# A change to a kernel

A Trainium2 kernel in raw Bass. Each change is traced through the code before it is run; then its result is given, and at the end why.

## The inputs

From the reference program:

~~~python
kernel_name = 'mk_lm_tower_d1_tok_ids1024_r4_3a3f6a'
~~~

The reference program's inputs, by name, type and shape:

~~~text
x: int32 [4, 512]
L0_tok_W: float32 [50257, 256]
L0_attn_Wq: float32 [256, 256]
L0_attn_bq: float32 [256]
L0_attn_Wk: float32 [256, 256]
L0_attn_bk: float32 [256]
L0_attn_Wv: float32 [256, 256]
L0_attn_bv: float32 [256]
L0_attn_Wo: float32 [256, 256]
L0_attn_bo: float32 [256]
L0_ffn_W_qkv: float32 [256, 768]
L0_ffn_b_qkv: float32 [768]
L0_ffn_W_gate: float32 [256, 8]
L0_ffn_b_gate: float32 [8]
L0_ffn_W_experts: float32 [8, 256, 256]
L0_ffn_b_experts: float32 [8, 256]
~~~

## The kernel

This version passes the check below. Parts that the changes do not touch are left out, as marked.

~~~python
from contextlib import ExitStack
import numpy as np
import concourse.bass as bass
from concourse import mybir
F32 = mybir.dt.float32
BF16 = mybir.dt.bfloat16
I32 = mybir.dt.int32
U32 = mybir.dt.uint32
ALU = mybir.AluOpType
ACT = mybir.ActivationFunctionType
AX = mybir.AxisListType
P = 128
B = 4
T = 512
NT = T // P
D = 256
NC = D // P
H = 16
HD = D // H
G = 4
GH = H // G
E = 8
TOP_K = 2
PARTS = 3
K_OF_Q = (3, 2, 1)
NB = sum(K_OF_Q)
SHIFT_ROW = NB * HD
KROWS = SHIFT_ROW + 2
VW = 32
VSTRIDE = 20
VCOLS = (H - 1) * VSTRIDE + VW
# ... lines 32 to 34 left out
SCALE = float(HD) ** -0.5
TWO_ONES = float(np.array([0x3F803F80], np.uint32).view(np.float32)[0])
LOCAL, FULL = 0, 1
LEAD = (7, 6)
TILES = (2, 4)
MAXIMA = (3, 4)
BANKS = (2, 4)
PV_LAG = (2, 1)
WARM = 11
START_ROWS, START_SHIFT = 21, 27
STAGES = ((LOCAL, 0), (LOCAL, 1), (LOCAL, 2), (FULL, 0), (LOCAL, 3), (FULL, 1), (FULL, 2), (FULL, 3))
LAST = len(STAGES) - 1
STAGE = {kb: s for s, kb in enumerate(STAGES)}
START = -1
# ... lines 49 to 70 stand in the diff
    return b * per_batch + k
def summed_before(per_stage):
    return [sum(per_stage[STAGES[i][0]] for i in range(s)) for s in range(len(STAGES) + 1)]
# ... lines 74 to 79 stand in the diff
        return (0, P) if w == 0 else (P, 3 * P)
    return (w % 2) * 2 * P, (w % 2 + 1) * 2 * P
def maxima_up_to(s, k):
    return MAXIMA_BEFORE[s] + (k + 1 if STAGES[s][0] == FULL else k + 1 + k // 2 + 1)
def maxima_up_to_row(r):
    s = next(i for i in range(len(STAGES)) if ROWS_BEFORE[i] <= r < ROWS_BEFORE[i + 1])
    return maxima_up_to(s, r - ROWS_BEFORE[s])
def rows_beside(s, u):
    kind = STAGES[s][0]
    head = u + LEAD[kind]
    if head < H:
# ... lines 91 to 93 left out
    after = STAGES[s + 1][0]
    first, end = (-(-TILES[after] * LEAD[after] * (head - H + j) // LEAD[kind]) for j in (0, 1))
    return [(s + 1, k) for k in range(first, end)]
def first_rows(t):
    k = 2 * (t - START_ROWS)
    return [(0, i) for i in (k, k + 1) if 0 <= k < LEAD[LOCAL] * TILES[LOCAL]]
def units_times_v(s, u):
    units = []
    if u == 0 and s > 0:
        units.append((s - 1, UNITS - 1))
    if PV_LAG[STAGES[s][0]] <= u < UNITS:
        units.append((s, u - PV_LAG[STAGES[s][0]]))
    return units
def shift_turned(s, u):
    if u % 4 == 2 and (u < 12 or s < LAST):
        return G * s + u // 4 + 1
    return None
def shift_half(s, u):
    return 1 if u == 14 and FULL in (STAGES[s][0], STAGES[min(s + 1, LAST)][0]) else STAGES[s][0]
def output_turned(s, u):
    kind = STAGES[s][0]
    if u == 1 and s > 0:
        return G * s - 1
    if u % 4 == 2 - kind and u > 4:
        return G * s + u // 4 - 1
    return None
def prep_jobs(what, b, step):
    jobs = []
# ... lines 122 to 131 stand in the diff
            jobs += [("eb", b, j) for j in range(2) if step == EB_STEP[j]]
    if what == "out":
        jobs += [("ao", b, c) for c in range(NC) if step == AO_STEP[c]]
        jobs += [("wo", b, j) for j in range(2) if step == WO_STEP[j]]
    if what == "moe" and step >= 0 and step % MOE_EVERY == 0 and step // MOE_EVERY < EXPERT_JOBS:
        jobs.append(("moe", b, step // MOE_EVERY))
    return jobs
def half_slot_jobs(s, t):
    if s > START and t < 0:
        s, t = s - 1, HALF_SLOTS + t
        if s == START:
            return []
    jobs = [("shift", 0, 0)] if s == START and t == START_SHIFT else []
    if s > START:
        if t % 2 == shift_half(s, t // 2) and shift_turned(s, t // 2) is not None:
            jobs.append(("shift", shift_turned(s, t // 2), 0))
        if t % 2 == 1 and output_turned(s, t // 2) is not None:
            jobs.append(("o", output_turned(s, t // 2), 0))
    for what, b, first in PREPS[s]:
        jobs += prep_jobs(what, b, t - first)
    return [job for job in jobs if job[0] not in READ_LATER] + [job for job in jobs if job[0] in READ_LATER]
def all_jobs():
    jobs = []
    for s in range(START, len(STAGES)):
        jobs += [job for t in range(HALF_SLOTS) for job in half_slot_jobs(s, t)]
    return jobs + [("o", G * len(STAGES) - 1, 0)]
JOBS = all_jobs()
JOB = {job: n for n, job in enumerate(JOBS)}
def tower(nc, x, tok_w, wq, bq, wk, bk, wv, bv, wo, bo, wqkv, bqkv, wg, bg, wexp, bexp, out):
    with ExitStack() as ctx:
        def sb(name, shape, dt=F32):
            return ctx.enter_context(nc.sbuf_tensor(name, shape, dt))
        def sem(name):
            return ctx.enter_context(nc.semaphore(name))
        ids = sb("ids", [P, B * NT], I32)
        h = sb("h", [P, B * NT, D])
        xn = sb("xn", [P, NT, D])
        xT_local = sb("xT_local", [P, NC, T])
        xT_full = [sb(f"xT_full{k}", [P, NC, T]) for k in (0, 1)]
        AOT = xT_local
        w_q = sb("w_q", [P, NC, D])
# ... lines 173 to 180 stand in the diff
        o_bias = sb("o_bias", [P, D])
        gate_bias = sb("gate_bias", [P, E])
        exp_bias = sb("exp_bias", [E, D])
        parts = sb("parts", [P, 4, PARTS, T], BF16)
        rest = sb("rest", [P, 2, T])
        QS = [sb(f"QS{k}", [P, H, T], BF16) for k in (0, 1)]
        KS = [sb(f"KS{k}", [P, H, T], BF16) for k in (0, 1)]
        VS = [sb(f"VS{k}", [P, NT, VCOLS]) for k in range(3)]
        prob = sb("prob", [P, 2, GH, T])
        prob_local = prob[:, :, :, :].rearrange("p s i (a w) -> p s a i w", a=2)
        OT = sb("OT", [P, T])
        AO = sb("AO", [P, NT, D])
        AF = sb("AF", [P, NT, D])
        neg_max = [sb(f"neg_max{k}", [P, NT, H]) for k in (0, 1)]
# ... lines 195 to 209 left out
        logit = sb("logit", [P, NT, E])
        neg_top = sb("neg_top", [P, NT])
        gexp = sb("gexp", [P, NT, E])
        gden = sb("gden", [P, NT])
        grec = sb("grec", [P, NT])
        above = sb("above", [P, NT, E, E])
        equal = sb("equal", [P, NT, E, E])
        combT = sb("combT", [E, T])
        before = sb("before", [P, E, E])
        rank = sb("rank", [P, NT, E])
        comb = [sb(f"comb{k}", [P, NT, E]) for k in (0, 1)]
        SC = [ctx.enter_context(nc.psum_tensor(f"SC{i}", [P, T], F32)) for i in (0, 1)]
        ST = [ctx.enter_context(nc.psum_tensor(f"ST{i}", [P, T], F32)) for i in range(3)]
        OB = ctx.enter_context(nc.psum_tensor("OB", [P, T], F32))
        R = [ctx.enter_context(nc.psum_tensor(f"R{i}", [P, T], F32)) for i in (0, 1)]
        scratch = [nc.dram_tensor(f"scratch{s}", [4, HD, PARTS, 8, T], BF16).ap() for s in range(len(STAGES))]
# ... lines 226 to 228 left out
        s_w2 = sem("other_weights_loaded")
# ... lines 230 to 239 left out
        s_xT = sem("xT")
# ... lines 241 to 245 left out
        s_v_ps = sem("v_in_psum")
        s_v = sem("v")
# ... lines 248 to 253 left out
        s_shT_ps = sem("shift_turned")
        s_shT = sem("shiftT")
        s_shrow = sem("shift_rows")
# ... lines 257 to 259 left out
        s_pv = sem("unit_times_v")
        s_OT = sem("OT")
        s_OT_ps = sem("OT_turned")
        s_rden = sem("reciprocals")
        s_norm = sem("group_normalised")
        s_hb = sem("bo_added")
        s_ao_ps = sem("AO_turned")
# ... lines 267 to 273 stand in the diff
        s_comb_ps = sem("comb_turned")
        s_combT = sem("combT")
        s_eb_ps = sem("expert_bias_in_psum")
        s_yb = sem("biases_added")
        s_moe_ps = sem("experts_in_psum")
        s_moe = sem("expert_added")
        s_yadd = sem("attention_added")
# ... lines 281 to 286 left out
        def bank_of(job):
            return R[JOB[job] % 2]
        def xT_of(p):
            kind, b = STAGES[p]
            return xT_local if kind == LOCAL else xT_full[b % 2]
        @block.sync
        def _(sp):
            sp.dma_start(ids[:, :], x).then_inc(s_ids, 16)
            for dst, src in ((w_q, wq), (w_k, wk), (w_v, wv)):
                sp.dma_start(dst[:, :, :], src.rearrange("(c p) n -> p c n", p=P)).then_inc(s_w, 16)
            for j, src in enumerate((bq, bk)):
                for c in range(NC):
                    sp.dma_start(qk_bias[LOCAL][:, j, c:c + 1], src[c * P:(c + 1) * P].unsqueeze(1)).then_inc(s_w, 16)
            for dst, src in ((v_bias[LOCAL], bv), (o_bias, bo)):
# ... lines 301 to 308 stand in the diff
            for j in range(2):
                for c in range(NC):
                    sp.dma_start(qk_bias[FULL][:, j, c:c + 1], bqkv[j * D + c * P:j * D + (c + 1) * P].unsqueeze(1))\
                        .then_inc(s_w2, 16)
            sp.dma_start(v_bias[FULL][:, :], bqkv[2 * D:3 * D].rearrange("(a n) -> a n", a=1).to_broadcast([P, D]))\
                .then_inc(s_w2, 16)
            sp.dma_start(gate_bias[:, :], bg.rearrange("(a n) -> a n", a=1).to_broadcast([P, E])).then_inc(s_w2, 16)
            sp.dma_start(exp_bias[:, :], bexp).then_inc(s_w2, 16)
            def write_parts(p, m):
                for i in (2 * m, 2 * m + 1):
                    for a, s_part in enumerate((s_part1, s_part2, s_part3)):
                        sp.wait_ge(s_part, at(p, 4, i + 1))
                        sp.dma_start(scratch[p][i, :, a].rearrange("r n t -> n r t"), parts[:, i, a, :])\
                            .then_inc(s_written[m], 16)
            def stack(p, m, a, of_k, written):
                sp.wait_ge(s_written[m], 32 * PARTS * written)
                if p >= 2:
                    per = BANKS[STAGES[p - 2][0]]
                    sp.wait_ge(s_st_ps, SCORES_BEFORE[p - 2] + per * 2 * NT * (m + 1))
                heads, n = slice(8 * m, 8 * (m + 1)), K_OF_Q[a]
                rows = slice(HD * sum(K_OF_Q[:a]), HD * sum(K_OF_Q[:a + 1]))
                part = scratch[p][2 * m + of_k].rearrange("r a n t -> r a (n t)")
                src = part[:, 0:n] if of_k else part[:, a:a + 1].to_broadcast([HD, n, 8 * T])
                sp.dma_start((QS, KS)[of_k][p % 2][rows, heads, :].rearrange("r n t -> r (n t)"), src)\
                    .then_inc(s_stacked[p % 2][m], 16)
            def shift_rows(group):
                s, g = group // G, group % G
                sp.wait_ge(s_shT, group + 1)
                for j in range(2):
                    sp.dma_start(QS[s % 2][SHIFT_ROW + j:SHIFT_ROW + j + 1, g * GH:(g + 1) * GH, :],
                                 shiftT[j * GH:(j + 1) * GH, :]).then_inc(s_shrow, 16)
            out_v = out.rearrange("b (w p) d -> b p w d", p=P)
            def write_out(b):
                sp.wait_ge(s_yadd, at(b, G, G))
                sp.dma_start(out_v[b], h[:, b * NT:(b + 1) * NT, :]).then_inc(s_out, 16)
            def prep(what, b, step):
                if what in ("local", "full"):
                    p = STAGE[(LOCAL, FULL)[what == "full"], b]
# ... lines 347 to 350 left out
            for t in range(HALF_SLOTS):
                if t == START_SHIFT:
                    shift_rows(0)
                for what, b, first in PREPS[START]:
                    prep(what, b, t - first)
                    for m in range(2):
                        if b == 0 and t - first == Q_STEP[2 * m + 1] + 4:
                            for piece in range(STACK_PIECES):
                                stack(0, m, piece // 2, piece % 2, 1)
# ... lines 360 to 371 stand in the diff
                    if s == 4 and u == 8:
                        write_out(0)
                    if s > 5 and u == 4:
                        write_out(s - 5)
            write_out(B - 1)
            for m in range(2):
                sp.wait_ge(s_written[m], 32 * PARTS * len(STAGES))
            sp.wait_ge(s_out, 16 * B)
        @block.gpsimd
        def _(pool):
# ... lines 382 to 401 left out
            pool.affine_select(out=before[:, :, :], in_=before[:, :, :], compare_op=ALU.is_gt, fill=0.0,
                               base=0, pattern=[[1, E], [-1, E]], channel_multiplier=0).then_inc(s_const, 1)
            def inv_std(p):
                pool.wait_ge(s_mv, at(p, 2, 2))
                pool.tensor_tensor(var_eps[:, :], var[:, :], eps[:, :], ALU.add).then_inc(s_eps, 1)
# ... lines 407 to 412 left out
            def add_bo(b):
                pool.wait_ge(s_xn, at(STAGE[LOCAL, b], NT, NT))
                for t in range(NT):
                    pool.tensor_tensor(h[:, b * NT + t, :], h[:, b * NT + t, :], o_bias[:, :], ALU.add)\
                        .then_inc(s_hb, 1)
            def mask(s, u):
                pool.wait_ge(s_prob, SCORES_BEFORE[s] + BANKS[LOCAL] * (u + 1))
# ... lines 420 to 422 left out
            def add_attention(b, g):
                pool.wait_ge(s_norm, G * STAGE[FULL, b] + g + 1)
                pool.wait_ge(s_moe, at(b, NT * E, NT * E))
                columns = slice(g * GH * HD, (g + 1) * GH * HD)
                rows = h[:, b * NT:(b + 1) * NT, columns]
                pool.tensor_tensor(rows, rows, AF[:, :, columns], ALU.add).then_inc(s_yadd, 1)
            def prep(what, b, step):
                if what in ("local", "full"):
                    p = STAGE[(LOCAL, FULL)[what == "full"], b]
# ... lines 432 to 438 left out
            for t in range(HALF_SLOTS):
# ... lines 440 to 445 left out
                for what, b, first in PREPS[START]:
                    prep(what, b, t - first)
                if t == 16:
                    pool.wait_ge(s_w, 16 * QK_LOADS)
            for s in range(len(STAGES)):
                kind, b = STAGES[s]
                for u in range(UNITS):
                    if kind == LOCAL:
                        mask(s, u)
                    for t in (2 * u, 2 * u + 1):
                        for what, c, first in PREPS[s]:
                            prep(what, c, t - first)
                    if s == 4 and 2 <= u < 2 + G:
                        add_attention(0, u - 2)
                    if s >= 5 and output_turned(s, u) is not None:
# ... lines 461 to 465 left out
        def _(act):
            def first_part(p, i):
# ... lines 468 to 471 left out
                act.activation(parts[:, i, 0, :], bank_of(("q", p, i))[:, :], ACT.Identity,
# ... lines 473 to 476 left out
            def copy_x(p, c):
                kind, b = STAGES[p]
                act.wait_ge(s_x_ps, at(p, NC, c + 1))
                if kind == FULL and b >= 2:
                    act.wait_ge(s_moe_ps, at(b - 1, EXPERT_JOBS, 0))
                if kind == LOCAL and b == 3:
                    act.wait_ge(s_wo_ps, at(1, 2, 2))
                elif kind == LOCAL and b > 0:
                    act.wait_ge(s_qk_ps, at(p, 4, 0))
                act.copy(xT_of(p)[:, c, :], bank_of(("x", p, c))[:, :]).then_inc(s_xT, 1)
            def copy_AO(b, c):
                act.wait_ge(s_ao_ps, at(b, NC, c + 1))
                if b in (0, 2):
                    act.wait_ge(s_qk_ps, at(STAGE[LOCAL, b // 2 + 2], 4, 4))
                else:
                    act.wait_ge(s_wo_ps, at(b, 2, 0))
                act.copy(AOT[:, c, :], bank_of(("ao", b, c))[:, :]).then_inc(s_ao, 1)
            def copy_shift(group):
# ... lines 495 to 497 left out
                turned = bank_of(("shift", group, 0))[:, :].bitcast(BF16)
# ... lines 499 to 504 left out
            def exps(s, u, e):
# ... lines 506 to 508 left out
                if e == 0:
                    of_local = kind == LOCAL and not (u < 2 and s > 0 and STAGES[s - 1][0] == FULL)
# ... lines 511 to 515 left out
                if kind == FULL:
                    act.activation(prob[:, u % 2, e, :], src[:, :], ACT.Exp, scale=SCALE).then_inc(s_prob, 1)
                else:
                    w = 2 * P if u % NT < NT - 1 else P
                    act.activation(prob_local[:, u % 2, u // 2 % 2, 2 * e:2 * e + 2, 0:w],
                                   src[:, :].rearrange("p (i w) -> p i w", i=2)[:, :, 0:w],
                                   ACT.Exp, scale=SCALE).then_inc(s_prob, 1)
            def prep(what, b, step):
                if what in ("local", "full"):
                    p = STAGE[(LOCAL, FULL)[what == "full"], b]
                    for c in range(NC):
# ... lines 527 to 533 stand in the diff
                            second_part(p, i)
                    for i in range(4):
                        if step == Q_STEP[i]:
                            first_part(p, i)
                    if what == "full" and step == COMB_STEP:
                        act.wait_ge(s_comb_ps, b + 1)
                        if b > 0:
                            act.wait_ge(s_eb_ps, at(b, 2, 0))
                        act.copy(combT[:, :], bank_of(("comb", b, 0))[0:E, :]).then_inc(s_combT, 1)
                if what == "out":
                    for c in range(NC):
# ... lines 545 to 549 left out
            for t in range(HALF_SLOTS):
                if t == START_SHIFT:
                    copy_shift(0)
                for what, b, first in PREPS[START]:
                    prep(what, b, t - first)
            act.wait_ge(s_w2, 16 * OTHER_LOADS)
            for s in range(len(STAGES)):
                kind, b = STAGES[s]
                for u in range(UNITS):
# ... lines 559 to 561 left out
                    if shift_turned(s, u) is not None and shift_half(s, u) == 0:
                        copy_shift(shift_turned(s, u))
                    for what, c, first in PREPS[s]:
                        prep(what, c, 2 * u - first)
# ... lines 566 to 570 left out
                    if shift_turned(s, u) is not None and shift_half(s, u) == 1:
                        copy_shift(shift_turned(s, u))
                    for what, c, first in PREPS[s]:
                        prep(what, c, 2 * u + 1 - first)
            copy_OT(G * len(STAGES) - 1)
        @block.vector
        def _(dve):
            def row_stats(p, t):
                kind, b = STAGES[p]
                if t == 0 and kind == LOCAL:
# ... lines 581 to 584 left out
            def mean_var(p):
# ... lines 586 to 588 left out
                dve.tensor_tensor(mean[:, :], mean_e, mean_o, ALU.add).then_inc(s_join, 1)
                dve.tensor_tensor(var[:, :], sq_e, sq_o, ALU.add).then_inc(s_join, 1)
                dve.wait_ge(s_join, at(p, 4, 3))
                dve.scalar_tensor_tensor(out=apart[:, :], in0=apart[:, :], scalar=0.25, in1=apart[:, :],
                                         op0=ALU.mult, op1=ALU.mult).then_inc(s_join, 1)
                dve.tensor_scalar(mean[:, :], mean[:, :], 0.5, None, ALU.mult).then_inc(s_mv, 1)
                dve.wait_ge(s_join, at(p, 4, 4))
                dve.scalar_tensor_tensor(out=var[:, :], in0=var[:, :], scalar=1.0 / D, in1=apart[:, :],
                                         op0=ALU.mult, op1=ALU.add).then_inc(s_mv, 1)
            def norm_apply(p, t):
                kind, b = STAGES[p]
                if t == 0:
                    dve.wait_ge(s_rstd, p + 1)
                    if p > 0:
                        dve.wait_ge(s_x_ps, at(p, NC, 0))
                dve.tensor_scalar(xn[:, t, :], h[:, b * NT + t, :], mean[:, t:t + 1], rstd[:, t:t + 1],
                                  ALU.subtract, ALU.mult).then_inc(s_xn, 1)
            def leave_rest(p, i):
                kind = STAGES[p][0]
                dve.wait_ge(s_part1, at(p, 4, i + 1))
                if 4 * p + i >= 2:
                    dve.wait_ge(s_part3, at(p, 4, i - 1))
                dve.scalar_tensor_tensor(out=rest[:, i % 2, :], in0=bank_of(("q", p, i))[:, :],
                                         scalar=qk_bias[kind][:, i % 2, i // 2:i // 2 + 1],
                                         in1=parts[:, i, 0, :], op0=ALU.add, op1=ALU.subtract)\
# ... lines 614 to 627 stand in the diff
                head, i = k // n, k % n
                r = ROWS_BEFORE[s] + k
                own_max, bank = neg_max[s % 2], SC[r % 2]
                dve.wait_ge(s_sc_ps, r + 1)
                if kind == FULL:
                    dve.tensor_reduce(own_max[:, i, head:head + 1], bank[:, :], AX.X, ALU.max,
                                      negate=True).then_inc(s_max, 1)
                elif i == 0:
                    for w in (0, 1):
                        first, last = window_columns(w)
                        dve.tensor_reduce(own_max[:, w, head:head + 1], bank[:, first:last], AX.X, ALU.max,
                                          negate=True).then_inc(s_max, 1)
                else:
                    dve.tensor_reduce(own_max[:, 2:4, head], bank[:, :].rearrange("p (w k) -> p w k", w=2), AX.X,
                                      ALU.max, negate=True).then_inc(s_max, 1)
# ... lines 643 to 653 left out
            def normalise(group):
# ... lines 655 to 657 left out
                o = bank_of(("o", group, 0))[:, :].rearrange("p (t i v) -> p t i v", t=NT, i=GH)
                if group > 0:
                    dve.wait_ge(s_norm, group)
                dve.reciprocal(rden[:, :, :], o[:, :, :, HD]).then_inc(s_rden, 1)
                dve.wait_ge(s_rden, group + 1)
                if kind == FULL and b > 0:
                    dve.wait_ge(s_yadd, at(b - 1, G, g + 1))
                if kind == LOCAL and b > 0:
                    dve.wait_ge(s_ao_ps, at(b - 1, NC, g // 2 + 1))
                dst = (AO, AF)[kind][:, :, g * GH * HD:(g + 1) * GH * HD]
                dve.tensor_tensor(dst.rearrange("p t (i d) -> p t i d", i=GH), o[:, :, :, 0:HD],
                                  rden[:, :, :].unsqueeze(3).to_broadcast([P, NT, GH, HD]), ALU.mult)\
                    .then_inc(s_norm, 1)
            def add_projected(b, j):
                dve.wait_ge(s_hb, at(b, NT, NT))
                dve.wait_ge(s_wo_ps, at(b, 2, j + 1))
                rows = h[:, b * NT + 2 * j:b * NT + 2 * j + 2, :]
                dve.tensor_tensor(rows, bank_of(("wo", b, j))[:, :].rearrange("p (t n) -> p t n", t=2), rows,
                                  ALU.add).then_inc(s_h2, 1)
            def gate_step(b, ins, k):
# ... lines 678 to 710 stand in the diff
                dve.wait_ge(s_eb_ps, at(b, 2, j + 1))
                rows = h[:, b * NT + 2 * j:b * NT + 2 * j + 2, :]
                dve.tensor_tensor(rows, bank_of(("eb", b, j))[:, :].rearrange("p (t n) -> p t n", t=2), rows,
                                  ALU.add).then_inc(s_yb, 1)
            def add_expert(b, n):
                e = n % E
                dve.wait_ge(s_moe_ps, at(b, EXPERT_JOBS, n + 1))
                if n == 0:
                    dve.wait_ge(s_yb, at(b, 2, 2))
                for half in range(2):
                    t = 2 * (n // E) + half
                    if e > 0:
                        dve.wait_ge(s_moe, at(b, NT * E, 2 * n + half - 1))
                    rows = h[:, b * NT + t, :]
                    dve.scalar_tensor_tensor(out=rows, in0=bank_of(("moe", b, n))[:, half * D:(half + 1) * D],
                                             scalar=comb[b % 2][:, t, e:e + 1], in1=rows,
                                             op0=ALU.mult, op1=ALU.add).then_inc(s_moe, 1)
            def prep(what, b, step):
                if what in ("local", "full"):
                    p = STAGE[(LOCAL, FULL)[what == "full"], b]
                    if step in (0, 1):
                        row_stats(p, 2 * step)
                        row_stats(p, 2 * step + 1)
                    if step == 1:
                        mean_var(p)
                    if step in (3, 4):
                        norm_apply(p, 2 * (step - 3))
# ... lines 738 to 745 stand in the diff
                            gate_weights(b, quarter)
                    for j in range(2):
                        if what == "full" and step == EB_STEP[j]:
                            add_biases(b, j)
                if what == "out":
                    for j in range(2):
                        if step == WO_STEP[j]:
                            add_projected(b, j)
            def half_slot(s, t, rows):
                for name, of, i in half_slot_jobs(s, t - 1):
                    if name == "q":
                        leave_rest(of, i)
                    if name == "o":
                        normalise(of)
                    if name == "moe":
                        add_expert(of, i)
                for step in rows:
                    maxima(*step)
                for what, b, first in PREPS[s]:
                    prep(what, b, t - first)
# ... lines 766 to 769 left out
            for v in VS:
# ... lines 771 to 774 left out
            dve.wait_ge(s_w2, 16 * OTHER_LOADS)
# ... lines 776 to 787 left out
        def _(pe):
            def claim(job):
                n = JOB[job]
                if n >= 2:
                    name, of, i = JOBS[n - 2]
                    if name == "shift":
                        pe.wait_ge(s_shT, of + 1)
                    if name == "o":
                        pe.wait_ge(s_norm, of + 1)
                    if name == "x":
                        pe.wait_ge(s_xT, at(of, NC, i + 1))
# ... lines 799 to 811 stand in the diff
                        pe.wait_ge(s_yb, at(of, 2, i + 1))
                    if name == "moe":
                        pe.wait_ge(s_moe, at(of, NT * E, 2 * i + 2))
                return bank_of(job)
            def keep_warm(n):
                for _ in range(n):
                    pe.matmul(OB[:, 0:D], ident[:, :], w_q[:, 0, :], start=True, stop=True)
            def turn_x(p, c):
                bank = claim(("x", p, c))
                for t in range(NT):
                    pe.wait_ge(s_xn, at(p, NT, t + 1))
                    mm = pe.transpose(bank[:, t * P:(t + 1) * P], xn[:, t, c * P:(c + 1) * P], ident[:, :])
                mm.then_inc(s_x_ps, 1)
            def project_qk(p, i, between):
                kind = STAGES[p][0]
                bank = claim(("q", p, i))
                pe.wait_ge(s_xT, at(p, NC, NC))
                j, m = i % 2, i // 2
                for c in range(NC):
                    w = (w_q, w_k)[j][:, c, m * P:(m + 1) * P] if kind == LOCAL else \
                        w_qkv[:, c, j * D + m * P:j * D + (m + 1) * P]
                    if c == 1:
                        between()
                    mm = pe.matmul(bank[:, :], w, xT_of(p)[:, c, :], start=(c == 0), stop=(c == NC - 1))
                mm.then_inc(s_qk_ps, 1)
# ... lines 837 to 859 stand in the diff
                for t in range(NT):
                    mm = pe.transpose(bank[0:E, t * P:(t + 1) * P], comb[b % 2][:, t, :], ident[:, :])
                mm.then_inc(s_comb_ps, 1)
            def expert_bias(b, j):
                bank = claim(("eb", b, j))
                pe.wait_ge(s_combT, b + 1)
                for t in (2 * j, 2 * j + 1):
                    mm = pe.matmul(bank[:, (t % 2) * D:(t % 2 + 1) * D], combT[:, t * P:(t + 1) * P], exp_bias[:, :],
                                   start=True, stop=True)
                mm.then_inc(s_eb_ps, 1)
            def turn_AO(b, c):
                bank = claim(("ao", b, c))
                pe.wait_ge(s_norm, G * STAGE[LOCAL, b] + 2 * (c + 1))
                for t in range(NT):
                    mm = pe.transpose(bank[:, t * P:(t + 1) * P], AO[:, t, c * P:(c + 1) * P], ident[:, :])
                mm.then_inc(s_ao_ps, 1)
            def project_out(b, j, between):
                bank = claim(("wo", b, j))
                pe.wait_ge(s_ao, at(b, NC, NC))
                for t in (2 * j, 2 * j + 1):
                    if t == 2 * j + 1:
                        between()
                    for c in range(NC):
                        mm = pe.matmul(bank[:, (t % 2) * D:(t % 2 + 1) * D], AOT[:, c, t * P:(t + 1) * P], w_o[:, c, :],
                                       start=(c == 0), stop=(c == NC - 1))
                mm.then_inc(s_wo_ps, 1)
            def expert(b, n, between):
                bank = claim(("moe", b, n))
                e = n % E
                for half in range(2):
                    if half == 1:
                        between()
                    t = 2 * (n // E) + half
                    for c in range(NC):
                        mm = pe.matmul(bank[:, half * D:(half + 1) * D], xT_full[b % 2][:, c, t * P:(t + 1) * P],
                                       w_exp[:, c, e, :], start=(c == 0), stop=(c == NC - 1))
                mm.then_inc(s_moe_ps, 1)
            def turn_shift(group):
                turned = claim(("shift", group, 0))[:, :].bitcast(BF16)
                pe.wait_ge(s_sh, group + 1)
                for t in range(NT):
                    mm = pe.transpose(turned[0:2 * GH, t * P:(t + 1) * P], shift[:, t, :], ident_bf[:, :])
                mm.then_inc(s_shT_ps, 1)
            def turn_O(group):
                bank = claim(("o", group, 0))
                pe.wait_ge(s_OT, group + 1)
                for t in range(NT):
                    mm = pe.transpose(bank[:, t * P:(t + 1) * P], OT[:, t * P:(t + 1) * P], ident[:, :])
                mm.then_inc(s_OT_ps, 1)
            def half_slot(s, t, rows):
                rows = list(rows)
                def between():
                    while rows:
                        row_scores(*rows.pop(0))
                for name, of, i in half_slot_jobs(s, t):
                    if name == "shift":
                        turn_shift(of)
                    if name == "o":
                        turn_O(of)
                    if name == "x":
                        turn_x(of, i)
                    if name == "q":
                        project_qk(of, i, between)
                    if name == "v":
                        project_v(of, i, between)
                    if name == "ao":
# ... lines 926 to 933 stand in the diff
                        expert_bias(of, i)
                    if name == "moe":
                        expert(of, i, between)
                between()
            def row_scores(s, k):
                kind = STAGES[s][0]
                n = TILES[kind]
# ... lines 941 to 946 left out
                bank, Q, K = SC[r % 2], QS[s % 2], KS[s % 2]
                if kind == FULL:
                    pe.matmul(bank[:, :], Q[0:SHIFT_ROW, head, i * P:(i + 1) * P], K[0:SHIFT_ROW, head, :],
                              start=True, stop=True).then_inc(s_sc_ps, 1)
                    return
                for w in (2 * i, 2 * i + 1):
                    first, last = window_columns(w)
                    pe.matmul(bank[:, first:last], Q[0:SHIFT_ROW, head, w * P:(w + 1) * P],
                              K[0:SHIFT_ROW, head, max(w - 1, 0) * P:(w + 1) * P],
                              start=(w % 2 == 0), stop=False, skip_group_check=True)
                    mm = pe.matmul(bank[:, last - P:last], ident_bf[:, :], mask_q[:, :], start=False,
                                   stop=(w % 2 == 1), skip_group_check=True)
                mm.then_inc(s_sc_ps, 1)
            def scores(s, u, e):
# ... lines 961 to 967 left out
                keys, bank, Q, K = slice(kt * P, (kt + 1) * P), ST[n % 3], QS[s % 2], KS[s % 2]
                if kind == FULL:
                    mm = pe.matmul(bank[:, :], K[0:KROWS, g * GH + e, keys], Q[0:KROWS, g * GH + e, :],
                                   start=True, stop=True)
                else:
                    w = 2 * P if kt < NT - 1 else P
                    for i in range(2):
                        head = g * GH + 2 * e + i
                        mm = pe.matmul(bank[:, i * 2 * P:i * 2 * P + w], K[0:KROWS, head, keys],
                                       Q[0:KROWS, head, kt * P:kt * P + w], start=(i == 0), stop=(i == 1),
                                       skip_group_check=True)
                mm.then_inc(s_st_ps, 1)
            def times_v(s, u):
                kind = STAGES[s][0]
                g, kt = u // NT, u % NT
                if kind == LOCAL:
# ... lines 984 to 991 stand in the diff
                columns = slice(0, T) if kind == FULL else slice(kt * P, kt * P + w)
                for i in range(GH):
                    p_of = prob[:, u % 2, i, :] if kind == FULL else prob_local[:, u % 2, u // 2 % 2, i, 0:w]
                    v = (g * GH + i) * VSTRIDE
                    mm = pe.matmul(OB[VW * i:VW * (i + 1), columns], VS[s % 3][:, kt, v:v + VW], p_of,
                                   start=(kt == 0), stop=(kt == NT - 1), skip_group_check=True)
                mm.then_inc(s_pv, 1)
            def slot(s, u):
# ... lines 1000 to 1015 left out
                if kind == LOCAL and u == UNITS - 1:
# ... lines 1017 to 1023 left out
            pe.wait_ge(s_w2, 16 * OTHER_LOADS)
# ... lines 1025 to 1032 left out
def kernel(**inputs):
# ... lines 1034 to 1037 left out
    for name in _INS:
# ... lines 1039 to 1043 left out
        args.append(nc.dram_tensor(f"in_{name}", a.shape, mybir.dt.from_np(a.dtype), kind="ExternalInput").ap())
    out = nc.dram_tensor("out", (B, T, D), F32, kind="ExternalOutput").ap()
# ... lines 1046 to 1048 left out
~~~

## The check

Each version is built for the chip and then run in the instruction-level simulator with its race detector on. The run must end, and the outputs must be finite and agree with the reference within bounds. A version can fail by a data race, a semaphore race, a deadlock, NaN or inf, wrong values, a read of memory that it has not written, or a refusal by the build. The simulator fills memory that was never written with NaN and refuses most reads of bytes that still belong to an earlier tile. The race detector takes semaphore waits and drains, with what follows from them, as order. Queue order serves between TensorE's matmuls and transposes, except in the row-tile case below; on another engine it does not order a compute instruction's write after an earlier compute instruction's read, whatever the distance. It also counts as data races, when nothing orders them, two engines on one PSUM bank and 32-partition quadrant, reads included; two matmuls from different row tiles of one tiling mode into one bank and quadrant; and two Pool instructions in which different Q7 cores both read or both write the same 16 partitions, the cores being counted from each operand's start partition. A wait on an engine's compute instruction covers its earlier compute instructions. Most reads of SBUF or PSUM bytes last written under another tensor's name are refused, padding included.

## Change 1, to the kernel above

~~~diff
--- before.py
+++ after.py
@@ -49,22 +49,22 @@
 PREPS = {
     START: (("local", 0, 0), ("local", 1, 12)),
     0: (("local", 2, 0),),
-    1: (("out", 0, 0), ("full", 0, 10)),
+    1: (("out", 0, 0), ("full", 0, 9)),
     2: (("out", 1, 0), ("local", 3, 9)),
     3: (("out", 2, 0), ("full", 1, 9), ("moe", 0, 0)),
     4: (("full", 2, 0), ("moe", 1, 0)),
-    5: (("out", 3, 0), ("full", 3, 10), ("moe", 2, 0)),
+    5: (("out", 3, 0), ("full", 3, 9), ("moe", 2, 0)),
     6: (("moe", 3, 0),),
     7: (),
 }
 HALF_SLOTS = 2 * UNITS
 X_STEP = (6, 7)
 Q_STEP = (9, 11, 13, 15)
-V_STEP = (10, 12)
-GATE_STEP, COMB_STEP, EB_STEP = 8, 18, (19, 20)
+V_STEP = ((10, 12), (8, 8, 9, 10))
+GATE_STEP, COMB_STEP, EB_STEP = 10, 20, (21, 22)
 AO_STEP, WO_STEP = (2, 6), (8, 9)
 MOE_EVERY = 2
-GATE_STEPS = 9
+GATE_STEPS = 12
 EXPERT_JOBS = NT * E // 2
 READ_LATER = ("q", "moe", "o")
 def at(b, per_batch, k):
@@ -74,6 +74,7 @@
 ROWS_BEFORE = summed_before([H * n for n in TILES])
 MAXIMA_BEFORE = summed_before([H * n for n in MAXIMA])
 SCORES_BEFORE = summed_before([UNITS * n for n in BANKS])
+V_BEFORE = summed_before([len(steps) for steps in V_STEP])
 MASKS_BEFORE = summed_before([UNITS, 0])
 def window_columns(w):
     if w < 2:
@@ -122,10 +123,8 @@
     if what in ("local", "full"):
         p = STAGE[(LOCAL, FULL)[what == "full"], b]
         jobs += [("x", p, c) for c in range(NC) if step == X_STEP[c]]
-        if what == "full" and step == GATE_STEP:
-            jobs.append(("gate", b, 0))
         jobs += [("q", p, i) for i in range(4) if step == Q_STEP[i]]
-        jobs += [("v", p, j) for j in range(2) if step == V_STEP[j]]
+        jobs += [("v", p, j) for j, v_step in enumerate(V_STEP[STAGES[p][0]]) if step == v_step]
         if what == "full" and step == COMB_STEP:
             jobs.append(("comb", b, 0))
         if what == "full":
@@ -173,8 +172,7 @@
         w_k = sb("w_k", [P, NC, D])
         w_v = sb("w_v", [P, NC, D])
         w_o = sb("w_o", [P, NC, D])
-        w_qkv = sb("w_qkv", [P, NC, 3 * D])
-        w_gate = sb("w_gate", [P, NC, E])
+        w_qkv = sb("w_qkv", [P, NC, 3 * D + E])
         w_exp = sb("w_exp", [P, NC, E, D])
         qk_bias = [sb(f"qk_bias{k}", [P, 2, NC]) for k in (0, 1)]
         v_bias = [sb(f"v_bias{k}", [P, D]) for k in (0, 1)]
@@ -267,7 +265,6 @@
         s_ao = sem("AOT")
         s_wo_ps = sem("projected")
         s_h2 = sem("h2")
-        s_gate_ps = sem("gate_in_psum")
         s_gs = sem("gate_steps")
         s_gexp = sem("gate_exp")
         s_comb = sem("comb")
@@ -301,8 +298,8 @@
                 sp.dma_start(dst[:, :], src.rearrange("(a n) -> a n", a=1).to_broadcast([P, D])).then_inc(s_w, 16)
             sp.wait_ge(s_rows[0], 16 * NT)
             sp.dma_start(w_o[:, :, :], wo.rearrange("(c p) n -> p c n", p=P)).then_inc(s_w2, 16)
-            sp.dma_start(w_qkv[:, :, :], wqkv.rearrange("(c p) n -> p c n", p=P)).then_inc(s_w2, 16)
-            sp.dma_start(w_gate[:, :, :], wg.rearrange("(c p) n -> p c n", p=P)).then_inc(s_w2, 16)
+            sp.dma_start(w_qkv[:, :, 0:3 * D], wqkv.rearrange("(c p) n -> p c n", p=P)).then_inc(s_w2, 16)
+            sp.dma_start(w_qkv[:, :, 3 * D:3 * D + E], wg.rearrange("(c p) n -> p c n", p=P)).then_inc(s_w2, 16)
             for c in range(NC):
                 sp.dma_start(w_exp[:, c, :, :], wexp[:, c * P:(c + 1) * P, :].rearrange("e p n -> p e n"))\
                     .then_inc(s_w2, 16)
@@ -360,12 +357,12 @@
             for s in range(len(STAGES)):
                 kind, b = STAGES[s]
                 for u in range(UNITS):
+                    if shift_turned(s, u) is not None:
+                        shift_rows(shift_turned(s, u))
                     if s < LAST and STACK_SLOT <= u < STACK_SLOT + 2 * STACK_PIECES:
                         piece = u - STACK_SLOT
                         sp.wait_ge(s_st_ps, SCORES_BEFORE[s] + BANKS[kind] * u + 1)
                         stack(s + 1, piece // STACK_PIECES, piece % STACK_PIECES // 2, piece % 2, s + 2)
-                    if shift_turned(s, u) is not None:
-                        shift_rows(shift_turned(s, u))
                     for t in (2 * u, 2 * u + 1):
                         for what, c, first in PREPS[s]:
                             prep(what, c, t - first)
@@ -527,7 +524,7 @@
                         if step == X_STEP[c]:
                             copy_x(p, c)
                     if what == "full" and step == GATE_STEP + 1:
-                        act.wait_ge(s_gs, at(b, GATE_STEPS, 3))
+                        act.wait_ge(s_gs, at(b, GATE_STEPS, 6))
                         act.activation(gexp[:, :, :], logit[:, :, :], ACT.Exp).then_inc(s_gexp, 1)
                     for i in range(4):
                         if step == Q_STEP[i] + 2:
@@ -614,14 +611,17 @@
                     .then_inc(s_rest, 1)
             def store_v(p, j):
                 kind = STAGES[p][0]
-                dve.wait_ge(s_v_ps, at(p, 2, j + 1))
+                dve.wait_ge(s_v_ps, V_BEFORE[p] + j + 1)
                 if p >= 3:
                     dve.wait_ge(s_pv, UNITS * (p - 2))
-                heads = VS[p % 3][:, 2 * j:2 * j + 2, 0:H * VSTRIDE].rearrange("p t (n v) -> p t n v", n=H)
+                bank, tiles = bank_of(("v", p, j)), 1 if kind == FULL else 2
+                heads = VS[p % 3][:, tiles * j:tiles * (j + 1), 0:H * VSTRIDE].rearrange("p t (n v) -> p t n v", n=H)
                 dve.tensor_tensor(heads[:, :, :, 0:HD],
-                                  bank_of(("v", p, j))[:, :].rearrange("p (t n d) -> p t n d", t=2, n=H),
+                                  bank[:, 0:tiles * D].rearrange("p (t n d) -> p t n d", t=tiles, n=H),
                                   v_bias[kind][:, :].rearrange("p (o n d) -> p o n d", o=1, n=H)
-                                  .to_broadcast([P, 2, H, HD]), ALU.add).then_inc(s_v, 1)
+                                  .to_broadcast([P, tiles, H, HD]), ALU.add).then_inc(s_v, 1)
+                if kind == FULL:
+                    dve.tensor_tensor(logit[:, j, :], bank[:, D:D + E], gate_bias[:, :], ALU.add).then_inc(s_gs, 1)
             def maxima(s, k):
                 kind = STAGES[s][0]
                 n = TILES[kind]
@@ -678,33 +678,30 @@
                 ins.then_inc(s_gs, 1)
                 dve.wait_ge(s_gs, at(b, GATE_STEPS, k))
             def gate_logits(b):
-                dve.wait_ge(s_gate_ps, b + 1)
-                gate_step(b, dve.tensor_tensor(
-                    logit[:, :, :], bank_of(("gate", b, 0))[:, 0:NT * E].rearrange("p (t e) -> p t e", t=NT),
-                    gate_bias[:, :].unsqueeze(1).to_broadcast([P, NT, E]), ALU.add), 1)
-                gate_step(b, dve.tensor_reduce(neg_top[:, :], logit[:, :, :], AX.X, ALU.max, negate=True), 2)
+                dve.wait_ge(s_gs, at(b, GATE_STEPS, NT))
+                gate_step(b, dve.tensor_reduce(neg_top[:, :], logit[:, :, :], AX.X, ALU.max, negate=True), 5)
                 gate_step(b, dve.tensor_tensor(logit[:, :, :], logit[:, :, :],
-                                               neg_top[:, :].unsqueeze(2).to_broadcast([P, NT, E]), ALU.add), 3)
+                                               neg_top[:, :].unsqueeze(2).to_broadcast([P, NT, E]), ALU.add), 6)
             def gate_weights(b, quarter):
                 by_e = gexp[:, :, :].unsqueeze(3).to_broadcast([P, NT, E, E])
                 by_j = gexp[:, :, :].unsqueeze(2).to_broadcast([P, NT, E, E])
                 if quarter == 0:
                     dve.wait_ge(s_gexp, b + 1)
-                    gate_step(b, dve.tensor_reduce(gden[:, :], gexp[:, :, :], AX.X, ALU.add), 4)
+                    gate_step(b, dve.tensor_reduce(gden[:, :], gexp[:, :, :], AX.X, ALU.add), 7)
                     dve.reciprocal(grec[:, :], gden[:, :])
                     dve.tensor_tensor(above[:, :, :, :], by_j, by_e, ALU.is_gt)
                 if quarter == 1:
-                    gate_step(b, dve.tensor_tensor(equal[:, :, :, :], by_j, by_e, ALU.is_equal), 5)
+                    gate_step(b, dve.tensor_tensor(equal[:, :, :, :], by_j, by_e, ALU.is_equal), 8)
                     gate_step(b, dve.tensor_tensor(equal[:, :, :, :], equal[:, :, :, :],
                                                    before[:, :, :].unsqueeze(1).to_broadcast([P, NT, E, E]),
-                                                   ALU.mult), 6)
+                                                   ALU.mult), 9)
                 if quarter == 2:
                     gate_step(b, dve.tensor_tensor(above[:, :, :, :], above[:, :, :, :], equal[:, :, :, :],
-                                                   ALU.add), 7)
-                    gate_step(b, dve.tensor_reduce(rank[:, :, :], above[:, :, :, :], AX.X, ALU.add), 8)
+                                                   ALU.add), 10)
+                    gate_step(b, dve.tensor_reduce(rank[:, :, :], above[:, :, :, :], AX.X, ALU.add), 11)
                 if quarter == 3:
                     gate_step(b, dve.scalar_tensor_tensor(out=rank[:, :, :], in0=rank[:, :, :], scalar=TOP_K - 0.5,
-                                                          in1=gexp[:, :, :], op0=ALU.is_lt, op1=ALU.mult), 9)
+                                                          in1=gexp[:, :, :], op0=ALU.is_lt, op1=ALU.mult), 12)
                     dve.tensor_tensor(comb[b % 2][:, :, :], rank[:, :, :],
                                       grec[:, :].unsqueeze(2).to_broadcast([P, NT, E]), ALU.mult).then_inc(s_comb, 1)
             def add_biases(b, j):
@@ -738,8 +735,8 @@
                         norm_apply(p, 2 * (step - 3) + 1)
                     if what == "full" and step == GATE_STEP:
                         gate_logits(b)
-                    for j in range(2):
-                        if step == V_STEP[j]:
+                    for j, v_step in enumerate(V_STEP[STAGES[p][0]]):
+                        if step == v_step:
                             store_v(p, j)
                     for quarter in range(4):
                         if what == "full" and step == GATE_STEP + 3 + 2 * quarter:
@@ -799,13 +796,13 @@
                     if name == "q":
                         pe.wait_ge(s_rest, at(of, 4, i + 1))
                     if name == "v":
-                        pe.wait_ge(s_v, at(of, 2, i + 1))
+                        pe.wait_ge(s_v, V_BEFORE[of] + i + 1)
+                        if STAGES[of][0] == FULL:
+                            pe.wait_ge(s_gs, at(STAGES[of][1], GATE_STEPS, i + 1))
                     if name == "ao":
                         pe.wait_ge(s_ao, at(of, NC, i + 1))
                     if name == "wo":
                         pe.wait_ge(s_h2, at(of, 2, i + 1))
-                    if name == "gate":
-                        pe.wait_ge(s_gs, at(of, GATE_STEPS, 1))
                     if name == "comb":
                         pe.wait_ge(s_combT, of + 1)
                     if name == "eb":
@@ -837,23 +834,17 @@
             def project_v(p, j, between):
                 kind = STAGES[p][0]
                 bank = claim(("v", p, j))
-                for t in (2 * j, 2 * j + 1):
+                if kind == FULL:
+                    pe.wait_ge(s_xT, at(p, NC, NC))
+                for t in (j,) if kind == FULL else (2 * j, 2 * j + 1):
                     if t == 2 * j + 1:
                         between()
                     for c in range(NC):
-                        w = w_v[:, c, :] if kind == LOCAL else w_qkv[:, c, 2 * D:3 * D]
-                        mm = pe.matmul(bank[:, (t % 2) * D:(t % 2 + 1) * D], xT_of(p)[:, c, t * P:(t + 1) * P], w,
+                        w = w_v[:, c, :] if kind == LOCAL else w_qkv[:, c, 2 * D:3 * D + E]
+                        first = t % 2 * D if kind == LOCAL else 0
+                        mm = pe.matmul(bank[:, first:first + w.shape[-1]], xT_of(p)[:, c, t * P:(t + 1) * P], w,
                                        start=(c == 0), stop=(c == NC - 1))
                 mm.then_inc(s_v_ps, 1)
-            def gate(b):
-                p = STAGE[FULL, b]
-                bank = claim(("gate", b, 0))
-                pe.wait_ge(s_xT, at(p, NC, NC))
-                for t in range(NT):
-                    for c in range(NC):
-                        mm = pe.matmul(bank[:, t * E:(t + 1) * E], xT_of(p)[:, c, t * P:(t + 1) * P], w_gate[:, c, :],
-                                       start=(c == 0), stop=(c == NC - 1))
-                mm.then_inc(s_gate_ps, 1)
             def turn_comb(b):
                 bank = claim(("comb", b, 0))
                 pe.wait_ge(s_comb, b + 1)
@@ -926,8 +917,6 @@
                         turn_AO(of, i)
                     if name == "wo":
                         project_out(of, i, between)
-                    if name == "gate":
-                        gate(of)
                     if name == "comb":
                         turn_comb(of)
                     if name == "eb":
@@ -984,8 +973,8 @@
                     pe.wait_ge(s_masked, MASKS_BEFORE[s] + u + 1)
                 else:
                     pe.wait_ge(s_prob, SCORES_BEFORE[s] + BANKS[FULL] * (u + 1))
-                if u in (0, 2):
-                    pe.wait_ge(s_v, at(s, 2, u // 2 + 1))
+                if kind == FULL and u < NT or u in (0, 2):
+                    pe.wait_ge(s_v, V_BEFORE[s] + (u if kind == FULL else u // 2) + 1)
                 if kt == 0 and G * s + g > 0:
                     pe.wait_ge(s_OT, G * s + g)
                 w = 2 * P if kt < NT - 1 else P
~~~

### Trace

1. Hunks, in order.
 - PREPS: ("full", 0) in stage 1 and ("full", 3) in stage 5 start at half slot 9 instead of 10. V_STEP becomes per kind, LOCAL (10, 12) and FULL (8, 8, 9, 10). GATE_STEP 8 to 10, COMB_STEP 18 to 20, EB_STEP to (21, 22), GATE_STEPS 9 to 12.
 - `V_BEFORE` is new: prefix sums of 2 per local stage and 4 per full stage.
 - prep_jobs: the "gate" job goes, and "v" jobs number 2 or 4.
 - SBUF: `w_gate` is folded into `w_qkv`, now 3*D+E = 776 columns.
 - Semaphore `s_gate_ps` goes.
 - SP loads: two DMAs into column slices of `w_qkv`.
 - SP loop: `shift_rows` now precedes `stack`.
 - ACT: the gexp wait moves from count 3 to 6 of `s_gs`.
 - DVE `store_v`: one token tile per full job, plus a `logit[:, j, :]` write that increments `s_gs`.
 - DVE gate: `gate_logits` waits for NT counts, and the later steps are renumbered 5 to 12.
 - DVE prep: loops over the new V_STEP.
 - PE claim: "v" waits on `s_v` by V_BEFORE and, for FULL, on `s_gs`; the "gate" clause goes.
 - PE `project_v`: 264 columns per full tile; `gate` and its dispatch go.
 - PE `times_v`: waits on `s_v` per key tile for FULL.

2. Schedule bounds. A stage has 32 half slots, taking UNITS as G*NT = 16, which fits the `u == 14` and `HALF_SLOTS = 2 * UNITS` uses. A full prep starting at 9 has its last eb at 9 + 22 = 31, inside the stage. The gate quarters are at GATE_STEP + 3 + 2q = 13, 15, 17, 19, and comb is at 20. With the old start of 10, eb would have fallen at 32, which explains the move to 9.

3. V counts. The stages are L L L F L F F F, so V_BEFORE is 0, 2, 4, 6, 10, 12, 16, 20, 24. Local stage 0 waits `s_v_ps` at 1 and 2, as before. Full stage 3 waits at 7 to 10. `project_v` increments once per job, and `store_v` increments `s_v` once per job, so the counts agree.

4. Does a full "v" matmul fit its bank? `w_qkv[:, c, 2 * D:3 * D + E]` has 264 columns, written to `bank[:, 0:264]`, which is 1056 bytes of a 2 KiB bank. The Trainium skill's PSUM page limits a matmul output to one bank, so this is legal. `start` on c == 0 clears the bank's bits, and only this one group uses it. The removed `gate` block carried the wait `s_xT` at (p, NC, NC); `project_v` now has that wait for FULL.

5. Weights. The two DMAs write columns 0:768 and 768:776 of `w_qkv`, each adding 16 to `s_w2`. The number of loads is unchanged, and PE waits `s_w2` at 16 * OTHER_LOADS. The bytes read are therefore all written.

6. Moved `shift_rows`. At u = 2, 6, 10 and 14 it waits `s_shT` at group + 1, then writes rows SHIFT_ROW and SHIFT_ROW+1 of QS. Could it now overwrite rows that stage s-1 still reads? Only the u = 14 call (group 4(s+1)) uses QS[(s+1) % 2], last read by stage s-1 scores. `s_shT` follows the ACT copy of a PE transpose issued late in stage s. Per the tensor-engine page, matmuls complete in program order, so those scores are done. The stack writes touch rows below SHIFT_ROW. No race arises here.

7. Bank claims for full 0 in stage 1: the jobs from prep come as x0 (step 6), x1 (7), v0, v1 (8), v2, q0 (9, q being in READ_LATER), v3 (10), q1 (11). Claims of a bank two jobs later wait `s_v` and `s_gs`. The `s_gs` wait for tile i is `at(b, 12, i + 1)`: v0 gives 1, v3 gives 4. PE does not need gate step 5 to issue v3, so its side runs on.

8. `s_gs` on DVE, by hand for b = 0. The steps are taken in order by `half_slot`, which calls `prep(what, b, t - first)`.
 - Step 8 (half slot 17): `store_v(p, 0)` and `store_v(p, 1)`, each ending with the logit write `.then_inc(s_gs, 1)`. The count is 2.
 - Step 9 (half slot 18): `store_v(p, 2)`. The count is 3.
 - Step 10 (half slot 19): prep tests `if what == "full" and step == GATE_STEP: gate_logits(b)` first, and only afterwards comes the loop `for j, v_step in enumerate(V_STEP[STAGES[p][0]])` with `store_v(p, j)`. FULL V_STEP[3] is 10 and GATE_STEP is 10, so both fall in this step, with the gate ahead.

9. `gate_logits(0)` begins with `dve.wait_ge(s_gs, at(b, GATE_STEPS, NT))`, which is 0*12 + 4 = 4. Can anything else raise `s_gs` from 3 to 4? The increments are in `gate_step`, which runs on DVE after this wait, and in the full branch of `store_v`, also on DVE. The fourth `store_v` stands behind the wait on the same queue. ACT only waits on `s_gs`, for 6, and PE only waits on it.

10. Could `store_v(p, 3)` have been called in an earlier step or by another branch? The changed prep is printed from norm_apply to the quarter loop, and `step == v_step` matches j = 3 only at 10. The calls for "q", "o" and "moe" in `half_slot` do not call it. So DVE stops for ever at its first full prep, in stage 1. PE then stalls on a bank claim or on scores banks that need DVE maxima, and SP and ACT follow.

11. Remaining places, briefly. The gate numbering is consistent otherwise: 4 logit adds, 5 and 6 in `gate_logits`, 7 to 12 in the quarters, 12 per batch. Rewriting `logit` for the next batch follows the previous batch's `s_gexp` wait on DVE. `logit` and its PSUM source sit in legal memories for VectorE, with one PSUM input. `times_v` waits on `s_v` at V_BEFORE + u + 1 for u < 4, which matches one tile per count.

12. Weighing. The work before half slot 19 of stage 1 shows no race or wrong read in the printed lines. The self-wait in step 9 is certain on every schedule, because one in-order queue both waits for the fourth count and holds its only producer behind that wait. The forecast is a deadlock on the first full-attention prep.

Verdict before the run: it deadlocks (chance of passing: 3 in 100).

### Result

The version deadlocked.

~~~text
DeadlockException: Deadlock detected!
simulate(): machine quiescent with 21 timeline(s) still parked — deadlock:
  core 0 I-1344: parked on SemWait { wait: SyncWait { sync_type: semaphore, id: 151, ant_name: Some("gate_steps"), wait_mode: sem_ge_imm, wait_value: Some(6), wait_reg: None }, receive_overhead_ns: 8 }
  core 0 I-269: parked on SemWait { wait: SyncWait { sync_type: semaphore, id: 138, ant_name: Some("transposed_scores"), wait_mode: sem_ge_imm, wait_value: Some(55), wait_reg: None }, receive_overhead_ns: 0 }
  core 0 I-2797: parked on SemWait { wait: SyncWait { sync_type: semaphore, id: 151, ant_name: Some("gate_steps"), wait_mode: sem_ge_imm, wait_value: Some(4), wait_reg: None }, receive_overhead_ns: 7 }
  core 0 I-5279: parked on SemWait { wait: SyncWait { sync_type: semaphore, id: 124, ant_name: Some("v"), wait_mode: sem_ge_imm, wait_value: Some(10), wait_reg: None }, receive_overhead_ns: 12 }
  core 0 I-899: parked on SemWait { wait: SyncWait { sync_type: semaphore, id: 139, ant_name: Some("probabilities"), wait_mode: sem_ge_imm, wait_value: Some(54), wait_reg: None }, receive_overhead_ns: 35 }
[cut]
~~~

## Trying a fix

Steps 8 to 10 found it: I-2797 is `gate_logits` waiting for `gate_steps` 4, ahead of its producer `store_v(p, 3)`. The adds must precede it. Likely the same circle in stage 4: `claim` for moe 4 awaits v 0 before `between()` issues the rows that `maxima` needs.

~~~diff
--- before.py
+++ after.py
@@ -734,9 +734,9 @@
                         norm_apply(p, 2 * (step - 3))
                         norm_apply(p, 2 * (step - 3) + 1)
-                    if what == "full" and step == GATE_STEP:
-                        gate_logits(b)
                     for j, v_step in enumerate(V_STEP[STAGES[p][0]]):
                         if step == v_step:
                             store_v(p, j)
+                    if what == "full" and step == GATE_STEP:
+                        gate_logits(b)
                     for quarter in range(4):
                         if what == "full" and step == GATE_STEP + 3 + 2 * quarter:
@@ -838,5 +838,5 @@
                     pe.wait_ge(s_xT, at(p, NC, NC))
                 for t in (j,) if kind == FULL else (2 * j, 2 * j + 1):
-                    if t == 2 * j + 1:
+                    if kind == FULL or t == 2 * j + 1:
                         between()
                     for c in range(NC):
~~~

The fourth logit add now stands before the wait for 4, so counts 5 and 6 follow and ACT's wait for 6 ends. Full v jobs issue their row scores after their own claim, so moe 4 can claim v 0's bank once `maxima` and `store_v` have run. The rows keep their order and half slot. What remains is a fault in left-out lines, such as the schedule of row scores, or one that the early stop hid. Chance of passing: 85 in 100.

The patched version passed the check.

The run confirms the reordering; the patched version was not run on a chip. It cures the deadlock and keeps the merged weights, per-tile V jobs and new steps. The second hunk was not tested alone: it rests on left-out lines that deal rows to half slots, and the try says "likely". It makes full V jobs issue pending row scores before their own matmuls, which gives up only that order on the PE queue.

## Why change 1 failed

The deciding rule comes from the code: a queue cannot pass its own wait to reach the only producer. A chip would hang too. The old kernel had no such cycle, because PE's `gate` incremented `s_gate_ps`.

The likely second cycle has its own rule: a bank claim may not wait on DVE work that stands behind scores PE has yet to issue. There the old moe claim looked back at the x job, which ACT frees.

The trace in hindsight. The forecast was right, for the right cause. Steps 8 and 9 decided it, and the message bears them out, although step 8 leans on the half-slot driver, which is partly left out. Step 6 likewise leans on a partly left-out ACT copy. The trace named no second fault. Step 7 followed the bank claims for stage 1 alone and did not test stage 4, half slot 8, where a moe job takes the bank of v0 while the row scores of that slot may still be unissued. That cycle is likely but was not shown by a run; the patched version issues the rows first.

To carry over. When work that increments a semaphore moves into steps of the engine that also waits on it, list that engine's calls in program order for the step where both fall, and check that every increment by that engine which the wait needs precedes the wait.
